# A change to a kernel

A Trainium2 kernel in raw Bass for eight cores. Each change is traced through the code before it is run; then its result is given, and at the end why.

## The inputs

From the reference program:

~~~python
kernel_name = 'mk_adj_preln_d1_adj_r2_3d3795'
_drawn_inputs = setup_inputs
def setup_inputs(seed: int=0):
    np.random.seed(seed)
    _w = jnp.asarray
    def _rec_inputs():
        import jax
        import jax.numpy as jnp
        _gk = jax.random.key(seed)
        x = -1.394e-06 + 0.9999 * jax.random.normal(jax.random.fold_in(_gk, 1), (8192, 256), jnp.float32)
        _a = jax.random.bernoulli(jax.random.fold_in(_gk, 2), 0.000488281, (8192, 8192))
        _a = jnp.logical_or(_a, jnp.swapaxes(_a, -1, -2))
        _a = jnp.logical_or(_a, jnp.eye(8192, dtype=bool))
        adj = _a.astype(jnp.int32)
        return (x, adj)
    x, adj = _rec_inputs()
    def _L0_gnn_setup():
        import jax, jax.numpy as jnp
        import numpy as np
        N = 4096
        IN_F = 256
        OUT_F = 256
        ALPHA = 0.2
        NEG_BIG = -9000000000000000.0
        key = jax.random.key(seed)
        k1, k2, k3, k4 = jax.random.split(key, 4)
        adjacency = jax.random.randint(k1, (N, N), 0, 2, dtype=jnp.int32)
        features = jax.random.normal(k2, (N, IN_F), dtype=jnp.float32)
        W = jax.random.normal(k3, (IN_F, OUT_F), dtype=jnp.float32) * (1.0 / np.sqrt(IN_F))
        attn = jax.random.normal(k4, (2 * OUT_F, 1), dtype=jnp.float32) * 0.05
        return {'adjacency': adjacency, 'features': features, 'W': W, 'attn': attn}
    _L0_gnn_all = _L0_gnn_setup()
    _L0_gnn_in = {k: v for k, v in _L0_gnn_all.items() if k in ('W', 'attn')}
    del _L0_gnn_all
    return {'x': x, 'adj': adj, 'L0_gnn_W': _L0_gnn_in['W'], 'L0_gnn_attn': _L0_gnn_in['attn']}
def setup_inputs(seed=0):
    import zlib
    import numpy as np
    out = dict(_drawn_inputs(seed))
    spreads = {}
    factors = {}
    for name, (base, spread) in spreads.items():
        noise = np.random.default_rng([zlib.crc32(name.encode()), seed]).standard_normal(out[name].shape)
        drawn = base * np.exp(spread * noise) if base else spread * noise
        out[name] = jnp.asarray(drawn.astype(out[name].dtype))
    for name, factor in factors.items():
        out[name] = (out[name] * factor).astype(out[name].dtype)
    return out
~~~

## The kernel

This version passes the check below. Parts that the changes do not touch are left out, as marked.

~~~python
import math
from contextlib import ExitStack
import numpy as np
import concourse.bass as bass
import concourse.mybir as mybir
FP32 = mybir.dt.float32
FP16 = mybir.dt.float16
BF16 = mybir.dt.bfloat16
I32 = mybir.dt.int32
ALU = mybir.AluOpType
ACT = mybir.ActivationFunctionType
AX = mybir.AxisListType
CORES = 8
PART = 128
N, F, O = 8192, 256, 256
ROWS = N // CORES
OWN = ROWS // PART
TILES = N // PART
GROUP = OWN
GROUPS = TILES // GROUP
KC = F // PART
PAIR = 2
PAIRS = TILES // PAIR
SLOPE = 0.2
LN_EPS = 1e-5
MASKED = 9e15
WEIGHT_SCALE = 64.0
VALUE_SCALE = 1024.0
SCORE_MOST = 5.9
SCORE_LEAST = -7.7
RDEN_MOST = 1.0
EDGE = 2.0 ** 96
REST_BITS = 13
X_RING, ADJ_RING, MASK_RING, WORD_RING, VALUE_RING = 2, 4, 6, 8, 3
MASK_LEAD = 4
HELD, HELD_BEFORE, HELD_BEFORE_FIRST = 5, 1, 3
BY_ACT = (2, 5) + (4,) * (GROUPS - 2)
ACT_OUTS = 4
NORM_STEPS = 2
PACK_STEPS = 3
WARM_FIRST, WARM_SECOND, WARM_THIRD = 12, 14, 8
CHUNK = 1024
CHUNKS = N // CHUNK
FOURS = TILES // 4
def build_program(nc):
    x_dram = nc.dram_tensor("x_nodes", [GROUPS, PART, GROUP, F], FP32, kind="ExternalInput").ap()
    adj_dram = nc.dram_tensor("adj_columns", [PAIRS, PART, PAIR, ROWS], I32, kind="ExternalInput").ap()
    adj_row_dram = nc.dram_tensor("adj_rows", [OWN, PART, N], I32, kind="ExternalInput").ap()
    w_dram = nc.dram_tensor("w_rows", [PART, KC, O], FP32, kind="ExternalInput").ap()
    score_dram = nc.dram_tensor("w_columns_attn", [PART, KC * F + 2 * KC], FP32, kind="ExternalInput").ap()
    out_dram = nc.dram_tensor("out_rows", [OWN, PART, O], FP32, kind="ExternalOutput").ap()
    s2_dram = nc.dram_tensor("s2_row", [TILES, PART], FP32, kind="Internal").ap()
    ctx = ExitStack()
    with ctx:
        def sb(name, shape, dt):
            return ctx.enter_context(nc.sbuf_tensor(name, shape, dt))
        def sem(name):
            return ctx.enter_context(nc.semaphore(name))
        ident = sb("ident", [PART, PART], FP32)
        ones = sb("ones", [PART, PART], FP32)
        neg_half = sb("neg_half", [PART, GROUP], FP32)
        ln_weight = sb("ln_weight", [PART, 1], FP32)
        ln_value = sb("ln_value", [PART, 1], FP32)
        w_sb = sb("w_sb", [PART, KC, O], FP32)
        score_sb = sb("score_sb", [PART, KC * F + 2 * KC], FP32)
        wT_sb = score_sb[:, 0:KC * F].rearrange("p (c f) -> p c f", c=KC)
        attn_col = score_sb[:, KC * F:].rearrange("p (c a) -> p c a", c=KC)
        wa_bc = sb("wa_bc", [PART, 2, F], FP32)
        x_own = sb("x_own", [PART, GROUP, F], FP32)
        stats = sb("stats", [PART, TILES, 6], FP32)
        mean_var = sb("mean_var", [PART, TILES, 2], FP32)
        sum_sq = sb("sum_sq", [PART, TILES], FP32)
        act_out = sb("act_out", [PART, ACT_OUTS, F], BF16)
        neg_mean = sb("neg_mean", [PART, TILES], FP32)
        var_eps = sb("var_eps", [PART, TILES], FP32)
        rstd = sb("rstd", [PART, TILES], FP32)
        raw_s2 = sb("raw_s2", [PART, TILES], FP32)
        s2_all = sb("s2_all", [PART, TILES], FP32)
        u_all = sb("u_all", [PART, TILES], FP32)
# ... lines 80 to 82 left out
        value_scale = sb("value_scale", [PART, TILES], FP32)
        raw_s1 = sb("raw_s1", [PART, OWN], FP32)
        s1_own = sb("s1_own", [PART, OWN], FP32)
        r_own = sb("r_own", [PART, OWN], FP32)
# ... lines 87 to 105 left out
        WORDS = {"x": X_RING * GROUP * F, "centred": 2 * GROUP * F, "adj": ADJ_RING * PAIR * ROWS,
                 "mask": MASK_RING * ROWS // 2, "word": WORD_RING * ROWS,
                 "value": VALUE_RING * GROUP * (F + 2)}
        GENERAL = TILES * F + 2 * N + 4 * CHUNK + 2 * 4 * PART
# ... lines 110 to 114 left out
        def part_of(name):
            return arena[:, start[name]:start[name] + WORDS[name]]
        x_ring = part_of("x").rearrange("p (b k f) -> p b k f", b=X_RING, k=GROUP)
# ... lines 118 to 123 left out
        HIGH, REST = 0, 1
        at = 0
        g_feat = arena[:, 0:TILES * F].rearrange("p (t f) -> p t f", t=TILES)
# ... lines 127 to 136 left out
        def high_half(words):
            return words.bitcast(FP16).rearrange("p (t two) -> p t two", two=2)[:, :, 1]
        def rest_half(words):
            return words.bitcast(FP16).rearrange("p (t two) -> p t two", two=2)[:, :, 0]
        acc = [ctx.enter_context(nc.psum_tensor(f"acc{t}", [PART, 512], FP32)) for t in range(OWN)]
        ps_r = [acc[0], acc[OWN // 2]]
        ps_wa = [acc[2][:, 0:F], acc[3][:, 0:F]]
# ... lines 144 to 146 left out
        attn_loaded = sem("attn_loaded")
        x_first = [sem(f"x_first{i}") for i in range(GROUP // 2)]
        x_loaded = [sem(f"x_loaded{i}") for i in range(X_RING)]
        adj_loaded = [sem(f"adj_loaded{i}") for i in range(ADJ_RING)]
        wa_done = sem("wa_done")
        wa_ready = sem("wa_ready")
# ... lines 153 to 159 left out
        centred_ready = sem("centred_ready")
        s1_dotted = sem("s1_dotted")
        s2_dotted = sem("s2_dotted")
# ... lines 163 to 193 left out
        g_x_loaded = sem("g_x_loaded")
# ... lines 195 to 219 left out
        def x_tile(j):
            return x_own[:, j, :] if j < GROUP else x_ring[:, (j // GROUP - 1) % X_RING, j % GROUP, :]
        def group_of(n):
            return slice(n * GROUP, (n + 1) * GROUP)
        def load_flag(eng):
            eng.wait_ge(over_ready, 1)
            return eng.value_load(over_any[0:1, 0:1], min_val=0, max_val=1)
        def in_general(eng, flag, hinted, general):
            eng.wait_ge(out_stored, 16 * OWN)
            name = f"general_{eng.engine.value}"
            eng.br_eq(flag, 0, on_true=name + "_end", on_false=name).branch_hint(hinted, "LikelyTaken")
            with nc.body(name, valid_engines=[eng.engine]):
                general()
                eng.br(name + "_end")
            nc.switch_bb(name + "_end")
        def act_measured(n):
            return sum(BY_ACT[:n])
        PARTS = ((0, GROUP // 2), (GROUP // 2, GROUP)) + tuple((n * GROUP, (n + 1) * GROUP) for n in range(1, GROUPS))
        PART_STARTS = {first: p for p, (first, _) in enumerate(PARTS)}
        def tiles_of(p):
            return slice(*PARTS[p])
        def last_part(n):
            return n + 1
        def chain_before(n):
            return n * NORM_STEPS + (n + 1 if n else 0) * PACK_STEPS
        def chain_normed(p):
            return p * PACK_STEPS + max(p, 1) * NORM_STEPS
        FIRST_STEPS = (GROUP - BY_ACT[0]) // 2
        VALUES_IN = ((0, 1), (2,), (3,), (4,), (5,), (6,), (7,), ())
        HIGHS_IN = ((0, 1, 2), (3,), (4,), (5,), (6,), (7,), (), ())
        ACT_MEASURED_IN = (((), (3,), (4,), (), (), (), (), ()),) \
            + (((0,), (1,), (2,), (3,), (), (), (), ()),) * (GROUPS - 1)
        MEASURED_IN = (((), (), (5,), (6, 7), (), (), (), ()),) \
            + (((4,), (5,), (6,), (7,), (), (), (), ()),) * (GROUPS - 1)
        OWN_DOTTED_BEFORE, OWN_DOTTED_AT = (4, 5), (6, 7)
        SCORED_AT, PACK_AT = 1, 2
        CENTRED_IN = ((), (), (), (0, 1), (2, 3), (4, 5), (6, 7), ())
        DOTTED_IN = ((), (), (), (), (0, 1), (2, 3), (4, 5), (6, 7))
        block = ctx.enter_context(nc.Block())
        @block.sync
        def _(sync):
            def load_x(n):
                if n - X_RING >= 1:
                    sync.wait_ge(centred_ready, (n - X_RING + 1) * GROUP)
                sync.dma_start(x_ring[:, (n - 1) % X_RING, :, :], x_dram[n]).then_inc(x_loaded[(n - 1) % X_RING], 16)
            def load_adj(m):
                if m >= ADJ_RING:
                    sync.wait_ge(mask_ready, (m - ADJ_RING + 1) * PAIR)
                sync.dma_start(adj_ring[:, m % ADJ_RING, :, :], adj_dram[m]).then_inc(adj_loaded[m % ADJ_RING], 16)
            for i in range(GROUP // 2):
                sync.dma_start(x_own[:, 2 * i:2 * i + 2, :], x_dram[0][:, 2 * i:2 * i + 2, :]).then_inc(x_first[i], 16)
            sync.dma_start(score_sb[:, :], score_dram).then_inc(attn_loaded, 16)
            load_x(1)
            load_adj(0)
            sync.dma_start(w_sb[:, :, :], w_dram).then_inc(w_loaded, 16)
            per_group = GROUP // PAIR
            for m in range(1, PAIRS):
                if m == PAIRS // 2:
                    hinted = sync.mark_branch_hint_location()
                load_adj(m)
                if m % per_group == 1 and 2 <= m // per_group + 1 < GROUPS:
                    load_x(m // per_group + 1)
            for t in range(OWN):
                if t == OWN - 1:
                    flag = load_flag(sync)
                sync.wait_ge(out_ready, t + 1)
                sync.dma_start(out_dram[t], out_rows[:, t, :]).then_inc(out_stored, 16)
            def general():
                for n in range(GROUPS):
                    sync.dma_start(g_feat[:, group_of(n), :], x_dram[n]).then_inc(g_x_loaded, 16)
                sync.wait_ge(g_s2T_ready, 1)
                sync.dma_start(s2_dram, s2T[:, :]).then_inc(g_s2_stored, 16)
                sync.wait_ge(g_s2_stored, 16)
                s2_row = s2_dram.rearrange("(one t) p -> one (t p)", one=1)
                sync.dma_start(g_s2, s2_row.to_broadcast([PART, N])).then_inc(g_s2_loaded, 16)
                for t in range(OWN):
                    for c in range(CHUNKS):
                        n = CHUNKS * t + c
                        if n:
                            sync.wait_ge(g_adj_read, n)
                        sync.dma_start(g_adj, adj_row_dram[t][:, c * CHUNK:(c + 1) * CHUNK]).then_inc(g_adj_loaded, 16)
                    sync.wait_ge(g_out_ready, t + 1)
                    sync.dma_start(out_dram[t], out_rows[:, 0, :]).then_inc(g_out_stored, 16)
                    sync.wait_ge(g_out_stored, 16 * t + 16)
            in_general(sync, flag, hinted, general)
        @block.gpsimd
        def _(pool):
# ... lines 307 to 319 left out
        def _(act):
            def make_mask(j):
                m = j // PAIR
                if j % PAIR == 0:
                    act.wait_ge(adj_loaded[m % ADJ_RING], 16 * (m // ADJ_RING + 1))
                if j >= MASK_RING:
                    act.wait_ge(word_ready, j - MASK_RING + 1)
                nc.scalar.activation(mask[:, j % MASK_RING, :], adj_ring[:, m % ADJ_RING, j % PAIR, :], ACT.Relu,
                                     scale=EDGE).then_inc(mask_ready, 1)
            def mean_by_act(n, k):
                if n == 0:
                    act.wait_ge(x_first[k // 2], 16)
                elif k == 0:
                    act.wait_ge(x_loaded[(n - 1) % X_RING], 16 * ((n - 1) // X_RING + 1))
                j, count = n * GROUP + k, act_measured(n) + k
                if count >= ACT_OUTS:
                    act.wait_ge(act_squares_ready, count - ACT_OUTS + 1)
                nc.scalar.activation(act_out[:, count % ACT_OUTS, :], x_tile(j), ACT.Copy, scale=-1.0 / F,
                                     accum_out=neg_mean[:, j:j + 1]).then_inc(act_mean_ready, 1)
            def squares_by_act(n, k):
                j, count = n * GROUP + k, act_measured(n) + k
                act.wait_ge(act_mean_ready, count + 1)
                nc.scalar.activation(act_out[:, count % ACT_OUTS, :], x_tile(j), ACT.Square, bias=neg_mean[:, j:j + 1],
                                     accum_out=sum_sq[:, j:j + 1]).then_inc(act_squares_ready, 1)
            def centre(n, k):
                if k < BY_ACT[n]:
                    act.wait_ge(act_mean_ready, act_measured(n) + k + 1)
                elif n == 0:
                    act.wait_ge(mean_ready, (k - BY_ACT[0]) // 2 + 1)
                elif k == BY_ACT[n]:
                    act.wait_ge(mean_ready, FIRST_STEPS + n)
                if n >= 2 and k == 0:
                    act.wait_ge(value_ready, (n - 1) * GROUP)
                j = n * GROUP + k
                nc.scalar.activation(centred[:, n % 2, k, :], x_tile(j), ACT.Relu, bias=neg_mean[:, j:j + 1]) \
                    .then_inc(centred_ready, 1)
            def exps(p):
                act.wait_ge(s2_ready, p + 1)
                nc.scalar.activation(u_all[:, tiles_of(p)], s2_all[:, tiles_of(p)], ACT.Exp,
                                     bias=ln_weight[:, 0:1], scale=1.0 - SLOPE).then_inc(exp_ready, 1)
                nc.scalar.activation(d_all[:, tiles_of(p)], s2_all[:, tiles_of(p)], ACT.Exp,
                                     bias=ln_value[:, 0:1], scale=SLOPE).then_inc(exp_ready, 1)
            def value_high(n, k):
                j = n * GROUP + k
                if j in PART_STARTS:
                    act.wait_ge(scale_ready, PART_STARTS[j] + 1)
                if n >= VALUE_RING:
                    act.wait_ge(word_used, j - VALUE_RING * GROUP + 1)
                nc.scalar.activation(values[:, n % VALUE_RING, k, HIGH, 0:F], centred[:, n % 2, k, :], ACT.Copy,
                                     scale=value_scale[:, j:j + 1]).then_inc(high_ready, 1)
            def keep_wa(a):
                act.wait_ge(wa_done, a + 1)
                nc.scalar.activation(wa_bc[:, a, :], ps_wa[a], ACT.Copy).then_inc(wa_ready, 1)
            def keep_r(half):
                rows = slice(half * ROWS // 2, (half + 1) * ROWS // 2)
                act.wait_ge(r_spread, half + 1)
                nc.scalar.activation(r_bc[:, rows], ps_r[half][:, :], ACT.Copy).then_inc(r_ready, 1)
            for k in range(BY_ACT[0]):
                mean_by_act(0, k)
            for k in range(BY_ACT[0]):
                squares_by_act(0, k)
            for k in range(GROUP):
                centre(0, k)
                if k == 5:
                    keep_wa(0)
            keep_wa(1)
            measured_before = BY_ACT[1] - sum(len(tiles) for tiles in ACT_MEASURED_IN[0])
            for k in range(measured_before):
                mean_by_act(1, k)
            for k in range(measured_before):
                squares_by_act(1, k)
            act.wait_ge(const_ready, 6)
            act.wait_ge(s1_ready, 1)
            nc.scalar.activation(r_own[:, :], s1_own[:, :], ACT.Exp, bias=ln_weight[:, 0:1], scale=SLOPE - 1.0) \
                .then_inc(r_exp_ready, 1)
            make_mask(0)
            exps(0)
            keep_r(0)
            value_high(0, 0)
            keep_r(1)
            value_high(0, 1)
            make_mask(1)
            for k in HIGHS_IN[0][2:]:
                value_high(0, k)
            for j in range(2, MASK_LEAD):
                make_mask(j)
            for g in range(GROUPS):
                n = g + 1
                if g == GROUPS // 2:
                    hinted = act.mark_branch_hint_location()
                for k in range(GROUP):
                    j = g * GROUP + k
                    if g == 0 and k == SCORED_AT:
                        exps(1)
                    if n < GROUPS:
                        for i in ACT_MEASURED_IN[g][k]:
                            mean_by_act(n, i)
                    for i in HIGHS_IN[k]:
# ... lines 418 to 428 left out
            def mean_of(t):
                act.wait_ge(rden_ready, t + 1)
                if t >= 2:
                    act.wait_ge(mean_T_done, t - 1)
                nc.scalar.activation(mean_rows[:, t % 2, :], acc[t][:, 0:F], ACT.Copy, scale=rden[:, t:t + 1]) \
                    .then_inc(mean_rows_ready, 1)
            def elu_neg(t):
                act.wait_ge(h_done, t + 1)
                if t >= 2:
                    act.wait_ge(out_ready, t - 1)
                nc.scalar.activation(neg_part[:, t % 2, :], acc[t][:, F:F + O], ACT.Relu, scale=-1.0) \
                    .then_inc(neg_ready, 1)
            def elu_exp(t):
                act.wait_ge(neg_ready, t + 1)
                nc.scalar.activation(exp_part[:, t % 2, :], neg_part[:, t % 2, :], ACT.Exp, scale=-1.0) \
                    .then_inc(exp_part_ready, 1)
            for t in range(OWN + 1):
                if t < OWN:
                    mean_of(t)
                if t > 0:
                    elu_neg(t - 1)
                    elu_exp(t - 1)
            flag = load_flag(act)
            def general():
                act.wait_ge(g_x_loaded, 16 * GROUPS)
                act.wait_ge(g_shift_ready, 1)
                for j in range(TILES):
                    last = nc.scalar.activation(g_feat[:, j, :], g_feat[:, j, :], ACT.Relu, bias=shift[:, j:j + 1],
                                                scale=rstd[:, j:j + 1])
                last.then_inc(g_feat_ready, 1)
                for t in range(OWN):
                    act.wait_ge(g_max_ready, t + 1)
                    nc.scalar.activation(g_score, g_score, ACT.Exp, bias=neg_max[:, 1:2], accum_out=g_den[:, 0:1]) \
                        .then_inc(g_w_ready, 1)
                    act.wait_ge(g_h_done, t + 1)
                    nc.scalar.activation(neg_part[:, 0, :], acc[3][:, 0:O], ACT.Relu, scale=-1.0) \
                        .then_inc(g_neg_ready, 1)
                    act.wait_ge(g_neg_ready, t + 1)
                    nc.scalar.activation(exp_part[:, 0, :], neg_part[:, 0, :], ACT.Exp, scale=-1.0) \
                        .then_inc(g_exp_ready, 1)
            in_general(act, flag, hinted, general)
        @block.vector
        def _(dve):
            def measure(n, k):
                j = n * GROUP + k
                if n == 0 and k % 2 == 0:
                    dve.wait_ge(x_first[k // 2], 16)
                if n > 0 and k == BY_ACT[n]:
                    dve.wait_ge(x_loaded[(n - 1) % X_RING], 16 * ((n - 1) // X_RING + 1))
                nc.vector.bn_stats(stats[:, j, :], x_tile(j)).then_inc(stats_done, 1)
            def means(first, end, step):
                groups_begun = (end - 1) // GROUP + 1
                dve.wait_ge(stats_done, end - act_measured(groups_begun))
                for j in range(first, end):
                    last = nc.vector.bn_aggr(mean_var[:, j, :], stats[:, j, :])
                last.then_inc(aggregated, 1)
                dve.wait_ge(aggregated, step + 1)
                nc.vector.tensor_scalar(neg_mean[:, first:end], mean_var[:, first:end, 0], -1.0, None, ALU.mult) \
                    .then_inc(mean_ready, 1)
            def means_of_group(n):
                means(n * GROUP + BY_ACT[n], (n + 1) * GROUP, FIRST_STEPS + n - 1)
            def norm_step(n, i):
                g = group_of(n)
                act_tiles = slice(n * GROUP, n * GROUP + BY_ACT[n])
                dve_tiles = slice(n * GROUP + BY_ACT[n], (n + 1) * GROUP)
                if i == 0:
                    dve.wait_ge(act_squares_ready, act_measured(n + 1))
                elif i == 1:
                    dve.wait_ge(aggregated, FIRST_STEPS + n)
                else:
                    dve.wait_ge(chain_step, chain_before(n) + i)
                if i == 0:
                    op = nc.vector.tensor_scalar(var_eps[:, act_tiles], sum_sq[:, act_tiles], 1.0 / F, LN_EPS,
                                                 ALU.mult, ALU.add)
                elif i == 1:
                    op = nc.vector.tensor_scalar(var_eps[:, dve_tiles], mean_var[:, dve_tiles, 1], LN_EPS, None,
                                                 ALU.add)
                op.then_inc(chain_step, 1)
            def dot(n, k, a, raw, dotted, place):
                j = n * GROUP + k
                dve.wait_ge(centred_ready, j + 1)
                nc.vector.scalar_tensor_tensor(out=dot_out[:, place, :], in0=centred[:, n % 2, k, :], scalar=1.0,
                                               in1=wa_bc[:, a, :], op0=ALU.mult, op1=ALU.mult,
                                               accum_out=raw[:, j:j + 1]).then_inc(dotted, 1)
            def dot_s2(n, k):
                if n == 0:
                    dve.wait_ge(s1_dotted, k + 1)
                else:
                    dve.wait_ge(s2_dotted, (n - 1) * GROUP + k + 1)
                dot(n, k, 1, raw_s2, s2_dotted, k)
            def finish_s2(p):
                dve.wait_ge(s2_dotted, PARTS[p][1])
                dve.wait_ge(rstd_ready, max(p, 1))
                nc.vector.tensor_tensor(s2_all[:, tiles_of(p)], raw_s2[:, tiles_of(p)], rstd[:, tiles_of(p)],
                                        ALU.mult).then_inc(s2_ready, 1)
            def cut(high, whole):
                return nc.vector.tensor_scalar(high.bitcast(I32), whole.bitcast(I32), REST_BITS, REST_BITS,
                                               ALU.logical_shift_right, ALU.logical_shift_left)
            def pack(p):
                tiles = tiles_of(p)
                n, k = PARTS[p][0] // GROUP, PARTS[p][0] % GROUP
                column = values[:, n % VALUE_RING, k:k + PARTS[p][1] - PARTS[p][0], :, F]
                dve.wait_ge(exp_ready, 2 * p + 2)
                cut(u_high[:, tiles], u_all[:, tiles]).then_inc(chain_step, 1)
                nc.vector.tensor_tensor(value_scale[:, tiles], rstd[:, tiles], d_all[:, tiles], ALU.mult) \
                    .then_inc(scale_ready, 1)
                if n >= VALUE_RING:
                    dve.wait_ge(word_used, (n - VALUE_RING + 1) * GROUP)
                nc.vector.tensor_copy(column[:, :, HIGH], d_all[:, tiles]).then_inc(chain_step, 1)
                dve.wait_ge(chain_step, chain_normed(p) + 1)
                nc.vector.tensor_copy(high_half(u_word[:, tiles]), u_high[:, tiles]).then_inc(u_word_ready, 1)
                nc.vector.tensor_tensor(rest_half(u_word[:, tiles]), u_all[:, tiles], u_high[:, tiles], ALU.subtract) \
                    .then_inc(u_word_ready, 1)
# ... lines 542 to 544 left out
            def value_rest(n, k):
                j = n * GROUP + k
                if j in PART_STARTS:
                    dve.wait_ge(chain_step, chain_normed(PART_STARTS[j]) + PACK_STEPS)
                dve.wait_ge(high_ready, j + 1)
                nc.vector.scalar_tensor_tensor(out=values[:, n % VALUE_RING, k, REST, 0:F],
                                               in0=centred[:, n % 2, k, :], scalar=value_scale[:, j:j + 1],
                                               in1=values[:, n % VALUE_RING, k, HIGH, 0:F],
                                               op0=ALU.mult, op1=ALU.subtract).then_inc(value_ready, 1)
            def weigh(j, rows=slice(0, ROWS), ready=word_ready):
                if j in PART_STARTS:
                    dve.wait_ge(u_word_ready, 2 * PART_STARTS[j] + 2)
                dve.wait_ge(mask_ready, j + 1)
                if j >= WORD_RING:
                    dve.wait_ge(word_used, j - WORD_RING + 1)
                nc.vector.scalar_tensor_tensor(out=word[:, j % WORD_RING, rows], in0=r_bc[:, rows],
                                               scalar=u_word[:, j:j + 1], in1=mask[:, j % MASK_RING, rows],
                                               op0=ALU.max, op1=ALU.min).then_inc(ready, 1)
            def dot_s1(k):
                if k == 0:
                    dve.wait_ge(wa_ready, 1)
                dot(0, k, 0, raw_s1, s1_dotted, k)
            for i in range(FIRST_STEPS):
                first = BY_ACT[0] + 2 * i
                measure(0, first)
                measure(0, first + 1)
                if i > 0:
                    means(first - 2, first, i - 1)
            means(GROUP - 2, GROUP, FIRST_STEPS - 1)
            for i in range(NORM_STEPS):
                norm_step(0, i)
            for k in range(GROUP):
                dot_s1(k)
            dve.wait_ge(s1_dotted, GROUP)
            dve.wait_ge(rstd_ready, 1)
            nc.vector.tensor_tensor(s1_own[:, :], raw_s1[:, :], rstd[:, 0:OWN], ALU.mult).then_inc(s1_ready, 1)
            dve.wait_ge(wa_ready, 2)
            dot_s2(0, 0)
            dot_s2(0, 1)
            dve.wait_ge(r_exp_ready, 1)
            cut(r_high[:, :], r_own[:, :]).then_inc(r_high_ready, 1)
            dot_s2(0, 2)
            dve.wait_ge(r_high_ready, 1)
            nc.vector.tensor_copy(high_half(r_word[:, :]), r_high[:, :]).then_inc(r_word_ready, 1)
            nc.vector.tensor_tensor(rest_half(r_word[:, :]), r_own[:, :], r_high[:, :], ALU.subtract) \
                .then_inc(r_word_ready, 1)
# ... lines 591 to 595 left out
            def last_scores(n):
                for i in DOTTED_IN[GROUP - 1]:
                    dot_s2(n, i)
                finish_s2(last_part(n))
            for g in range(GROUPS):
                n = g + 1
                more = n < GROUPS
# ... lines 603 to 637 left out
            def denominator(t):
                dve.wait_ge(row_summed, t + 1)
                nc.vector.reciprocal(rden[:, t:t + 1], acc[t][:, F:F + 1]).then_inc(rden_ready, 1)
            def keep_T(t):
                dve.wait_ge(mean_T_done, t + 1)
                if t >= 2:
                    dve.wait_ge(h_done, t - 1)
                nc.vector.tensor_copy(mean_T[:, t % 2, :], acc[t][:, 0:KC * PART]).then_inc(mean_T_ready, 1)
            def add_x(t):
                dve.wait_ge(neg_ready, t + 1)
                nc.vector.scalar_tensor_tensor(out=x_plus[:, t % 2, :], in0=acc[t][:, F:F + O], scalar=0.0,
                                               in1=x_own[:, t, :], op0=ALU.max, op1=ALU.add).then_inc(x_plus_ready, 1)
            def finish_rows(t):
                dve.wait_ge(x_plus_ready, t + 1)
                dve.wait_ge(exp_part_ready, t + 1)
                nc.vector.scalar_tensor_tensor(out=out_rows[:, t, :], in0=exp_part[:, t % 2, :], scalar=-1.0,
                                               in1=x_plus[:, t % 2, :], op0=ALU.add, op1=ALU.add).then_inc(out_ready, 1)
            def check_scores():
                nc.vector.tensor_reduce(extremes[:, 0:1], s2_all[:, :], op=ALU.max, axis=AX.X).then_inc(check_step, 1)
                nc.vector.tensor_reduce(extremes[:, 1:2], s2_all[:, :], op=ALU.min, axis=AX.X).then_inc(check_step, 1)
                nc.vector.tensor_reduce(extremes[:, 2:3], s1_own[:, :], op=ALU.min, axis=AX.X).then_inc(check_step, 1)
                dve.wait_ge(check_step, 3)
                for i, limit, op in ((0, SCORE_MOST, ALU.is_le), (1, SCORE_LEAST, ALU.is_ge),
                                     (2, -SCORE_MOST, ALU.is_ge)):
                    nc.vector.tensor_scalar(within[:, i:i + 1], extremes[:, i:i + 1], limit, None, op) \
                        .then_inc(check_step, 1)
            def check_rows():
                dve.wait_ge(rden_ready, OWN)
                nc.vector.tensor_reduce(extremes[:, 3:4], rden[:, :], op=ALU.max, axis=AX.X).then_inc(check_step, 1)
                dve.wait_ge(check_step, 7)
                nc.vector.tensor_scalar(within[:, 3:4], extremes[:, 3:4], RDEN_MOST, None, ALU.is_le) \
                    .then_inc(check_step, 1)
                dve.wait_ge(check_step, 8)
                nc.vector.tensor_reduce(all_within[:, :], within[:, :], op=ALU.min, axis=AX.X).then_inc(within_ready, 1)
            dve.wait_ge(s2_ready, len(PARTS))
            check_scores()
            for t in range(OWN):
# ... lines 675 to 690 left out
            def general():
                nc.vector.tensor_tensor(shift[:, :], neg_mean[:, :], rstd[:, :], ALU.mult).then_inc(g_shift_ready, 1)
                dve.wait_ge(g_s2T_done, 1)
                nc.vector.tensor_copy(s2T[:, :], acc[1][0:TILES, 0:PART]).then_inc(g_s2T_ready, 1)
                dve.wait_ge(g_s2_loaded, 16)
                def scores(t, c):
                    n = CHUNKS * t + c
                    columns = slice(c * CHUNK, (c + 1) * CHUNK)
                    dve.wait_ge(g_adj_loaded, 16 * n + 16)
                    if n:
                        dve.wait_ge(g_step, 3 * n)
                    if c == 0 and t > 0:
                        dve.wait_ge(g_summed, FOURS * t)
                    nc.vector.tensor_scalar(g_edge, g_adj, 0.0, 0.5, ALU.is_gt, ALU.subtract).then_inc(g_adj_read, 1)
                    nc.vector.tensor_scalar(g_raw, g_s2[:, columns], s1_own[:, t:t + 1], None, ALU.add) \
                        .then_inc(g_step, 1)
                    dve.wait_ge(g_step, 3 * n + 1)
                    nc.vector.scalar_tensor_tensor(out=g_leaky, in0=g_raw, scalar=SLOPE, in1=g_raw, op0=ALU.mult,
                                                   op1=ALU.max).then_inc(g_step, 1)
                    dve.wait_ge(g_step, 3 * n + 2)
                    dve.wait_ge(g_adj_read, n + 1)
                    nc.vector.scalar_tensor_tensor(out=g_score[:, columns], in0=g_edge, scalar=2 * MASKED, in1=g_leaky,
                                                   op0=ALU.mult, op1=ALU.min).then_inc(g_step, 1)
                for t in range(OWN):
                    for c in range(CHUNKS):
                        scores(t, c)
                    dve.wait_ge(g_step, 3 * CHUNKS * (t + 1))
                    nc.vector.tensor_reduce(neg_max[:, 0:1], g_score, op=ALU.max, axis=AX.X).then_inc(g_top_ready, 1)
                    dve.wait_ge(g_top_ready, t + 1)
                    nc.vector.tensor_scalar(neg_max[:, 1:2], neg_max[:, 0:1], -1.0, None, ALU.mult) \
                        .then_inc(g_max_ready, 1)
                    for q in range(FOURS):
                        dve.wait_ge(g_wT_done, FOURS * t + q + 1)
                        if FOURS * t + q >= 2:
                            dve.wait_ge(g_summed, FOURS * t + q - 1)
                        nc.vector.tensor_copy(g_wT[:, q % 2, :], acc[1 + q % 2][:, :]).then_inc(g_wT_ready, 1)
                    dve.wait_ge(g_w_ready, t + 1)
                    nc.vector.reciprocal(g_den[:, 1:2], g_den[:, 0:1]).then_inc(g_rden_ready, 1)
                    dve.wait_ge(g_rden_ready, t + 1)
                    dve.wait_ge(g_summed, FOURS * (t + 1))
                    nc.vector.tensor_scalar(mean_rows[:, 0, :], acc[0][:, 0:F], g_den[:, 1:2], None, ALU.mult) \
                        .then_inc(g_mean_ready, 1)
                    dve.wait_ge(g_meanT_done, t + 1)
                    nc.vector.tensor_copy(mean_T[:, 0, :], acc[3][:, 0:KC * PART]).then_inc(g_meanT_ready, 1)
                    dve.wait_ge(g_neg_ready, t + 1)
                    nc.vector.scalar_tensor_tensor(out=x_plus[:, 0, :], in0=acc[3][:, 0:O], scalar=0.0,
                                                   in1=x_own[:, t, :], op0=ALU.max, op1=ALU.add).then_inc(g_xp_ready, 1)
                    dve.wait_ge(g_xp_ready, t + 1)
                    dve.wait_ge(g_exp_ready, t + 1)
                    if t > 0:
                        dve.wait_ge(g_out_stored, 16 * t)
                    nc.vector.scalar_tensor_tensor(out=out_rows[:, 0, :], in0=exp_part[:, 0, :], scalar=-1.0,
                                                   in1=x_plus[:, 0, :], op0=ALU.add, op1=ALU.add) \
                        .then_inc(g_out_ready, 1)
            in_general(dve, flag, hinted, general)
        @block.tensor
        def _(pe):
            def keep_clock_up(n):
                for _ in range(n):
                    nc.tensor.matmul(acc[OWN - 1][:, 0:PART], ones[:, :], ones[:, :], start=True, stop=True)
            pe.wait_ge(const_ready, 1)
            keep_clock_up(WARM_FIRST)
            pe.wait_ge(attn_loaded, 16)
            for a in range(2):
                for c in range(KC):
                    last = nc.tensor.matmul(ps_wa[a],
                                            attn_col[:, c, a:a + 1].to_broadcast([PART, PART]), wT_sb[:, c, :],
                                            start=(c == 0), stop=(c == KC - 1))
                last.then_inc(wa_done, 1)
            keep_clock_up(WARM_SECOND)
            pe.wait_ge(const_ready, 6)
# ... lines 762 to 799 left out
            def transpose_means(t):
                pe.wait_ge(mean_rows_ready, t + 1)
                for c in range(KC):
                    last = nc.tensor.transpose(acc[t][:, c * PART:(c + 1) * PART],
                                               mean_rows[:, t % 2, c * PART:(c + 1) * PART], ident[:, :])
                last.then_inc(mean_T_done, 1)
            def apply_w(t):
                if t == 0:
                    pe.wait_ge(w_loaded, 16)
                pe.wait_ge(mean_T_ready, t + 1)
                for c in range(KC):
                    last = nc.tensor.matmul(acc[t][:, F:F + O], mean_T[:, t % 2, c * PART:(c + 1) * PART],
                                            w_sb[:, c, :], start=(c == 0), stop=(c == KC - 1))
                last.then_inc(h_done, 1)
            def add_held(t, first, end):
                for j in range(TILES - HELD + first, TILES - HELD + end):
                    if t == 0:
                        pe.wait_ge(word_ready, j + 1)
                        pe.wait_ge(value_ready, j + 1)
                    last = add(j, t)
                if end == HELD:
                    last.then_inc(row_summed, 1)
# ... lines 822 to 834 left out
            def general():
                nc.tensor.transpose(acc[1][0:TILES, 0:PART], s2_all[:, :], ident[:, :]).then_inc(g_s2T_done, 1)
                pe.wait_ge(g_s2T_ready, 1)
                pe.wait_ge(g_feat_ready, 1)
                def transpose_w(t, q):
                    if FOURS * t + q >= 2:
                        pe.wait_ge(g_wT_ready, FOURS * t + q - 1)
                    for j in range(4):
                        at = (4 * q + j) * PART
                        last = nc.tensor.transpose(acc[1 + q % 2][:, j * PART:(j + 1) * PART], g_score[:, at:at + PART],
                                                   ident[:, :])
                    last.then_inc(g_wT_done, 1)
                for t in range(OWN):
                    pe.wait_ge(g_w_ready, t + 1)
                    if t > 0:
                        pe.wait_ge(g_mean_ready, t)
                    transpose_w(t, 0)
                    for q in range(FOURS):
                        if q + 1 < FOURS:
                            transpose_w(t, q + 1)
                        pe.wait_ge(g_wT_ready, FOURS * t + q + 1)
                        for j in range(4):
                            node = 4 * q + j
                            last = nc.tensor.matmul(acc[0][:, 0:F], g_wT[:, q % 2, j * PART:(j + 1) * PART],
                                                    g_feat[:, node, :], start=(node == 0), stop=(node == TILES - 1))
                        last.then_inc(g_summed, 1)
                    pe.wait_ge(g_mean_ready, t + 1)
                    if t > 0:
                        pe.wait_ge(g_out_ready, t)
                    for c in range(KC):
                        last = nc.tensor.transpose(acc[3][:, c * PART:(c + 1) * PART],
                                                   mean_rows[:, 0, c * PART:(c + 1) * PART], ident[:, :])
                    last.then_inc(g_meanT_done, 1)
                    pe.wait_ge(g_meanT_ready, t + 1)
                    for c in range(KC):
                        last = nc.tensor.matmul(acc[3][:, 0:O], mean_T[:, 0, c * PART:(c + 1) * PART], w_sb[:, c, :],
                                                start=(c == 0), stop=(c == KC - 1))
                    last.then_inc(g_h_done, 1)
            in_general(pe, flag, hinted, general)
def kernel(x, adj, L0_gnn_W, L0_gnn_attn):
    import concourse.bacc as bacc
    from concourse.bass_utils import run_bass_kernel_spmd
    x, adj = np.asarray(x), np.asarray(adj)
    w, attn = np.asarray(L0_gnn_W), np.asarray(L0_gnn_attn)
    w_rows = np.ascontiguousarray(w.reshape(KC, PART, O).transpose(1, 0, 2))
    w_columns = w.T.reshape(KC, PART, F).transpose(1, 0, 2).reshape(PART, KC * F)
    attn_columns = attn.reshape(2, KC, PART).transpose(2, 1, 0).reshape(PART, 2 * KC)
    w_columns_attn = np.ascontiguousarray(np.concatenate([w_columns, attn_columns], axis=1))
    in_maps = []
    for core in range(CORES):
        own = slice(core * ROWS, (core + 1) * ROWS)
        nodes = np.roll(np.arange(N), -core * ROWS)
        adj_own = adj[own][:, nodes]
        in_maps.append({
            "x_nodes": np.ascontiguousarray(x[nodes].reshape(GROUPS, GROUP, PART, F).transpose(0, 2, 1, 3)),
            "adj_columns": np.ascontiguousarray(adj_own.T.reshape(PAIRS, PAIR, PART, ROWS).transpose(0, 2, 1, 3)),
            "adj_rows": np.ascontiguousarray(adj_own.reshape(OWN, PART, N)),
            "w_rows": w_rows, "w_columns_attn": w_columns_attn,
        })
    nc = bacc.Bacc("TRN2", target_bir_lowering=False, num_devices=CORES)
    build_program(nc)
    res = run_bass_kernel_spmd(nc, in_maps, core_ids=list(range(CORES)))
    return np.concatenate([res.results[core]["out_rows"].reshape(ROWS, O) for core in range(CORES)])
~~~

## The check

Each version is built for the chip and then run in the instruction-level simulator with its race detector on. The run must end, and the outputs must be finite and agree with the reference within bounds. A version can fail by a data race, a semaphore race, a deadlock, NaN or inf, wrong values, a read of memory that it has not written, or a refusal by the build. The simulator fills memory that was never written with NaN and refuses most reads of bytes that still belong to an earlier tile.

## Change 1, to the kernel above

~~~diff
--- before.py
+++ after.py
@@ -38,12 +38,13 @@
 ACT_OUTS = 4
 NORM_STEPS = 2
 PACK_STEPS = 3
-WARM_FIRST, WARM_SECOND, WARM_THIRD = 12, 14, 8
+WARM_FIRST, WARM_SECOND, WARM_THIRD = 20, 12, 6
 CHUNK = 1024
 CHUNKS = N // CHUNK
 FOURS = TILES // 4
 def build_program(nc):
-    x_dram = nc.dram_tensor("x_nodes", [GROUPS, PART, GROUP, F], FP32, kind="ExternalInput").ap()
+    x_own_dram = nc.dram_tensor("x_own_pairs", [GROUP // 2, PART, 2, F], FP32, kind="ExternalInput").ap()
+    x_dram = nc.dram_tensor("x_nodes", [GROUPS - 1, PART, GROUP, F], FP32, kind="ExternalInput").ap()
     adj_dram = nc.dram_tensor("adj_columns", [PAIRS, PART, PAIR, ROWS], I32, kind="ExternalInput").ap()
     adj_row_dram = nc.dram_tensor("adj_rows", [OWN, PART, N], I32, kind="ExternalInput").ap()
     w_dram = nc.dram_tensor("w_rows", [PART, KC, O], FP32, kind="ExternalInput").ap()
@@ -65,7 +66,7 @@
         score_sb = sb("score_sb", [PART, KC * F + 2 * KC], FP32)
         wT_sb = score_sb[:, 0:KC * F].rearrange("p (c f) -> p c f", c=KC)
         attn_col = score_sb[:, KC * F:].rearrange("p (c a) -> p c a", c=KC)
-        wa_bc = sb("wa_bc", [PART, 2, F], FP32)
+        wa_bc = sb("wa_bc", [PART, F], FP32)
         x_own = sb("x_own", [PART, GROUP, F], FP32)
         stats = sb("stats", [PART, TILES, 6], FP32)
         mean_var = sb("mean_var", [PART, TILES, 2], FP32)
@@ -247,7 +248,7 @@
         FIRST_STEPS = (GROUP - BY_ACT[0]) // 2
         VALUES_IN = ((0, 1), (2,), (3,), (4,), (5,), (6,), (7,), ())
         HIGHS_IN = ((0, 1, 2), (3,), (4,), (5,), (6,), (7,), (), ())
-        ACT_MEASURED_IN = (((), (3,), (4,), (), (), (), (), ()),) \
+        ACT_MEASURED_IN = (((0, 1), (2, 3), (4,), (), (), (), (), ()),) \
             + (((0,), (1,), (2,), (3,), (), (), (), ()),) * (GROUPS - 1)
         MEASURED_IN = (((), (), (5,), (6, 7), (), (), (), ()),) \
             + (((4,), (5,), (6,), (7,), (), (), (), ()),) * (GROUPS - 1)
@@ -261,19 +262,19 @@
             def load_x(n):
                 if n - X_RING >= 1:
                     sync.wait_ge(centred_ready, (n - X_RING + 1) * GROUP)
-                sync.dma_start(x_ring[:, (n - 1) % X_RING, :, :], x_dram[n]).then_inc(x_loaded[(n - 1) % X_RING], 16)
+                sync.dma_start(x_ring[:, (n - 1) % X_RING, :, :], x_dram[n - 1]).then_inc(x_loaded[(n - 1) % X_RING], 16)
             def load_adj(m):
                 if m >= ADJ_RING:
                     sync.wait_ge(mask_ready, (m - ADJ_RING + 1) * PAIR)
                 sync.dma_start(adj_ring[:, m % ADJ_RING, :, :], adj_dram[m]).then_inc(adj_loaded[m % ADJ_RING], 16)
-            for i in range(GROUP // 2):
-                sync.dma_start(x_own[:, 2 * i:2 * i + 2, :], x_dram[0][:, 2 * i:2 * i + 2, :]).then_inc(x_first[i], 16)
-            sync.dma_start(score_sb[:, :], score_dram).then_inc(attn_loaded, 16)
+            for i in range(2):
+                sync.dma_start(x_own[:, 2 * i:2 * i + 2, :], x_own_dram[i]).then_inc(x_first[i], 16)
+            load_adj(0)
             load_x(1)
-            load_adj(0)
+            load_adj(1)
             sync.dma_start(w_sb[:, :, :], w_dram).then_inc(w_loaded, 16)
             per_group = GROUP // PAIR
-            for m in range(1, PAIRS):
+            for m in range(2, PAIRS):
                 if m == PAIRS // 2:
                     hinted = sync.mark_branch_hint_location()
                 load_adj(m)
@@ -285,8 +286,10 @@
                 sync.wait_ge(out_ready, t + 1)
                 sync.dma_start(out_dram[t], out_rows[:, t, :]).then_inc(out_stored, 16)
             def general():
-                for n in range(GROUPS):
-                    sync.dma_start(g_feat[:, group_of(n), :], x_dram[n]).then_inc(g_x_loaded, 16)
+                for i in range(GROUP // 2):
+                    sync.dma_start(g_feat[:, 2 * i:2 * i + 2, :], x_own_dram[i]).then_inc(g_x_loaded, 16)
+                for n in range(1, GROUPS):
+                    sync.dma_start(g_feat[:, group_of(n), :], x_dram[n - 1]).then_inc(g_x_loaded, 16)
                 sync.wait_ge(g_s2T_ready, 1)
                 sync.dma_start(s2_dram, s2T[:, :]).then_inc(g_s2_stored, 16)
                 sync.wait_ge(g_s2_stored, 16)
@@ -367,32 +370,28 @@
                     act.wait_ge(word_used, j - VALUE_RING * GROUP + 1)
                 nc.scalar.activation(values[:, n % VALUE_RING, k, HIGH, 0:F], centred[:, n % 2, k, :], ACT.Copy,
                                      scale=value_scale[:, j:j + 1]).then_inc(high_ready, 1)
-            def keep_wa(a):
-                act.wait_ge(wa_done, a + 1)
-                nc.scalar.activation(wa_bc[:, a, :], ps_wa[a], ACT.Copy).then_inc(wa_ready, 1)
+            def keep_wa():
+                act.wait_ge(wa_done, 2)
+                nc.scalar.activation(wa_bc[:, :], ps_wa[1], ACT.Copy).then_inc(wa_ready, 1)
             def keep_r(half):
                 rows = slice(half * ROWS // 2, (half + 1) * ROWS // 2)
                 act.wait_ge(r_spread, half + 1)
                 nc.scalar.activation(r_bc[:, rows], ps_r[half][:, :], ACT.Copy).then_inc(r_ready, 1)
+            act.dma_start(score_sb[:, :], score_dram).then_inc(attn_loaded, 16)
+            for i in range(2, GROUP // 2):
+                act.dma_start(x_own[:, 2 * i:2 * i + 2, :], x_own_dram[i]).then_inc(x_first[i], 16)
             for k in range(BY_ACT[0]):
                 mean_by_act(0, k)
             for k in range(BY_ACT[0]):
                 squares_by_act(0, k)
             for k in range(GROUP):
                 centre(0, k)
-                if k == 5:
-                    keep_wa(0)
-            keep_wa(1)
-            measured_before = BY_ACT[1] - sum(len(tiles) for tiles in ACT_MEASURED_IN[0])
-            for k in range(measured_before):
-                mean_by_act(1, k)
-            for k in range(measured_before):
-                squares_by_act(1, k)
+            keep_wa()
+            make_mask(0)
             act.wait_ge(const_ready, 6)
             act.wait_ge(s1_ready, 1)
             nc.scalar.activation(r_own[:, :], s1_own[:, :], ACT.Exp, bias=ln_weight[:, 0:1], scale=SLOPE - 1.0) \
                 .then_inc(r_exp_ready, 1)
-            make_mask(0)
             exps(0)
             keep_r(0)
             value_high(0, 0)
@@ -450,7 +449,7 @@
                     elu_exp(t - 1)
             flag = load_flag(act)
             def general():
-                act.wait_ge(g_x_loaded, 16 * GROUPS)
+                act.wait_ge(g_x_loaded, 16 * (GROUPS - 1 + GROUP // 2))
                 act.wait_ge(g_shift_ready, 1)
                 for j in range(TILES):
                     last = nc.scalar.activation(g_feat[:, j, :], g_feat[:, j, :], ACT.Relu, bias=shift[:, j:j + 1],
@@ -504,18 +503,18 @@
                     op = nc.vector.tensor_scalar(var_eps[:, dve_tiles], mean_var[:, dve_tiles, 1], LN_EPS, None,
                                                  ALU.add)
                 op.then_inc(chain_step, 1)
-            def dot(n, k, a, raw, dotted, place):
+            def dot(n, k, wa, raw, dotted, place):
                 j = n * GROUP + k
                 dve.wait_ge(centred_ready, j + 1)
                 nc.vector.scalar_tensor_tensor(out=dot_out[:, place, :], in0=centred[:, n % 2, k, :], scalar=1.0,
-                                               in1=wa_bc[:, a, :], op0=ALU.mult, op1=ALU.mult,
+                                               in1=wa, op0=ALU.mult, op1=ALU.mult,
                                                accum_out=raw[:, j:j + 1]).then_inc(dotted, 1)
             def dot_s2(n, k):
                 if n == 0:
                     dve.wait_ge(s1_dotted, k + 1)
                 else:
                     dve.wait_ge(s2_dotted, (n - 1) * GROUP + k + 1)
-                dot(n, k, 1, raw_s2, s2_dotted, k)
+                dot(n, k, wa_bc[:, :], raw_s2, s2_dotted, k)
             def finish_s2(p):
                 dve.wait_ge(s2_dotted, PARTS[p][1])
                 dve.wait_ge(rstd_ready, max(p, 1))
@@ -562,8 +561,8 @@
                                                op0=ALU.max, op1=ALU.min).then_inc(ready, 1)
             def dot_s1(k):
                 if k == 0:
-                    dve.wait_ge(wa_ready, 1)
-                dot(0, k, 0, raw_s1, s1_dotted, k)
+                    dve.wait_ge(wa_done, 1)
+                dot(0, k, ps_wa[0], raw_s1, s1_dotted, k)
             for i in range(FIRST_STEPS):
                 first = BY_ACT[0] + 2 * i
                 measure(0, first)
@@ -578,7 +577,7 @@
             dve.wait_ge(s1_dotted, GROUP)
             dve.wait_ge(rstd_ready, 1)
             nc.vector.tensor_tensor(s1_own[:, :], raw_s1[:, :], rstd[:, 0:OWN], ALU.mult).then_inc(s1_ready, 1)
-            dve.wait_ge(wa_ready, 2)
+            dve.wait_ge(wa_ready, 1)
             dot_s2(0, 0)
             dot_s2(0, 1)
             dve.wait_ge(r_exp_ready, 1)
@@ -886,7 +885,8 @@
         nodes = np.roll(np.arange(N), -core * ROWS)
         adj_own = adj[own][:, nodes]
         in_maps.append({
-            "x_nodes": np.ascontiguousarray(x[nodes].reshape(GROUPS, GROUP, PART, F).transpose(0, 2, 1, 3)),
+            "x_own_pairs": np.ascontiguousarray(x[own].reshape(GROUP // 2, 2, PART, F).transpose(0, 2, 1, 3)),
+            "x_nodes": np.ascontiguousarray(x[nodes[ROWS:]].reshape(GROUPS - 1, GROUP, PART, F).transpose(0, 2, 1, 3)),
             "adj_columns": np.ascontiguousarray(adj_own.T.reshape(PAIRS, PAIR, PART, ROWS).transpose(0, 2, 1, 3)),
             "adj_rows": np.ascontiguousarray(adj_own.reshape(OWN, PART, N)),
             "w_rows": w_rows, "w_columns_attn": w_columns_attn,
~~~

### Trace

1. Hunks, in order.
 - Warm-up counts become 20/12/6. New input `x_own_pairs` has shape [4,128,2,256] and `x_nodes` becomes [7,128,8,256].
 - `wa_bc` shrinks from [128,2,256] to [128,256].
 - `ACT_MEASURED_IN[0]` becomes (0,1),(2,3),(4).
 - Sync: `load_x` indexes `n-1`, only pairs 0 and 1 of `x_own` load here, the adj/x order changes, and the loop starts at 2.
 - Sync general: four pair loads plus seven group loads.
 - ACT: `keep_wa` once, from acc[3]. ACT issues the score DMA and `x_first[2..3]`. The pre-measuring block is removed and `make_mask(0)` moves up.
 - ACT general: `g_x_loaded` threshold.
 - DVE: `dot` takes an operand, `dot_s1` reads `ps_wa[0]` (acc[2]) after `wa_done`, and `wa_ready` is waited at 1.
 - Host: the two arrays are built.

2. Does the host layout match? GROUP=8 and ROWS=1024. `x[own]` is 1024x256, reshaped to (4,2,128,256) and transposed to (4,128,2,256), which is the declared shape. Pair i, member b is tile 2i+b, and the DMA writes `x_own[:, 2*i:2*i+2]`. `nodes[:ROWS]` after the roll by -core*1024 equals `own`, so the node order agrees. `nodes[ROWS:]` holds 7168 nodes and reshapes to (7,8,128,256). Group n lives at index n-1: n=1 reads 0 and n=7 reads 6. In bounds.

3. Sync trips. Is a load lost by starting at m=2? `load_adj(0)` and `load_adj(1)` are explicit. The old m=1 trip met `m % 4 == 1`, but `2 <= 1//4+1` is false, so it loaded no x. m=5 still gives `load_x(2)`, m=9 `load_x(3)`, m=25 `load_x(7)`; m=29 gives 8, excluded. m=4 waits `mask_ready` 2 and m=5 waits 4. ACT makes masks 0..3 before its group loop without needing x group 2. m=31 waits 56, as before. The order adj0, x1, adj1, w has no wait in it.

4. ACT-issued DMAs. SP and ACT both may issue plain DMAs (Trainium skill, "DMA: Bandwidth & Descriptors"). The order between the two queues is not relied on: each `x_first[i]` has one DMA and reaches 16. ACT means of tiles 0,1 wait `x_first[0]`. DVE measures tiles 2..7 and waits `x_first[1]`, `[2]`, `[3]` at even k. ACT `centre(0,k)` for k=2,3 waits `mean_ready` 1, for 4,5 waits 2, for 6,7 waits 3; each follows a DVE measure that already waited for that pair. The score load still raises `attn_loaded` to 16, which PE waits for. These DMAs precede every ACT wait, so nothing can hold them back.

5. The direct PSUM read. Operands are `in0=centred` (SBUF) and `in1=acc[2][:,0:256]` (PSUM) with immediate scalar 1.0. The Trainium skill's PSUM page allows at most one tensor input from PSUM for a VectorE instruction, and there is exactly one here. The read is fp32 and outputs stay in SBUF. Both are [128,256].

6. Is acc[2] written before the read? PE's a=0 group ends with `wa_done` 1 on its last matmul, and `dot_s1(0)` waits for 1. The second increment comes from the same in-order PE stream, so value 1 can only mean a=0 is complete. A semaphore race is not present.

7. Bank collisions during the eight dots. The page warns that two engines on one bank and quadrant collide, even at other addresses. PE next writes acc[3], then `keep_clock_up` writes acc[7]. ACT `keep_wa` reads acc[3] only after `wa_done` 2. `ps_r` is acc[0] and acc[4]. Each acc tensor is 512 fp32, a whole bank. So nothing printed touches acc[2] at that time.

8. When does PE next need acc[2]? Lines 762 to 799 and `add` are left out. The printed dependency: DVE executes `dve.wait_ge(s1_dotted, GROUP)` before producing `s1_own`, `r_high`, `r_word` or any word from `weigh`. Products entering `add` depend on those words, so row sums in acc[2] follow the reads. The acc[3] read by ACT precedes `keep_r`, whose `r_bc` DVE needs to make words. An unseen wait on `wa_ready` at 2 would now never be met, since only one increment remains; the printed waits on it are both at 1 or removed (`dot_s1` now uses `wa_done`), and the rest is not guessed.

9. `wa_bc` consumers: `dot_s2` passes `wa_bc[:, :]`, written from `ps_wa[1]`, the second attention half. The old index was a=1, so the values are the same. `wa_ready` reaches 1 after `keep_wa`, and DVE waits 1 before the first `dot_s2`. `dot_s2(0,k)` still waits `s1_dotted` for `dot_out` place k.

10. Startup cycle? ACT runs mean/square 0,1, then the centres, which need `mean_ready` 1..3. DVE produces all three before `norm_step(0,0)`, whose wait is `act_squares_ready` 2, already supplied. `keep_wa` waits only for PE. `make_mask(0)` waits `adj_loaded[0]`, fed by an early sync DMA with no wait. Then ACT waits `s1_ready`, needing centres and `wa_done`. No cycle. Mask order 0,1,2,3 is kept.

11. Removed pre-measurement. Old: 5-2=3 tiles before the loop, then 3 and 4. New lists contain 0..4 once each. `mean_by_act(1,0)` carries the `x_loaded[0]` wait of 16 and now runs at step 0, ahead of the others. Counts are 2..6. Counts 2 and 3 need no ring wait; count 4 needs squares 1 and count 5 needs squares 2, both met by group 0. Count 6 at step 2 needs squares 3, the square of group 1 tile 0.

12. Is that square issued by then? The squares' position is in left-out lines 418 to 428. Count 6 has slack: it asks only for tile 0's square, two steps after its mean. Steady groups measure one tile per step: there count c asks for c-3, the square belonging to the mean three steps earlier. A square issued with its own step, or one step late, satisfies both. Slots 2,3,0,1,2 show the reuse is guarded by the same wait.

13. Later consumers: `CENTRED_IN` begins group 1 centring at step 3, after the step 2 mean of tile 4. Its wait for k=4 is `act_mean_ready` 7, reached. `norm_step(1,0)` needs `act_squares_ready` 7. The last tile remains in step 2 as before, so the final producer is no later in the step order. Step 1 `exps(1)` stays before the means, and the moved means wait on no DVE result.

14. General path: four increments plus seven give 11*16=176, equal to `16 * (GROUPS - 1 + GROUP // 2)`. All 64 tiles of `g_feat` are written. The wait asks for the full sum, so partial completions cannot satisfy it.

15. Forecast: no printed line leads to a fault. The riskiest new access is DVE reading acc[2] directly. Its arrival is closed by `dve.wait_ge(wa_done, 1)` and its release by `dve.wait_ge(s1_dotted, GROUP)` ahead of everything that feeds PE's sums. The remaining doubt lies in the left-out PE and squares lines. A pass is expected.

Verdict before the run: it passes the check (chance of passing: 88 in 100).

### Result

The version passed the check. It also gave the right result on a Trainium2 chip.

## Why change 1 passed

A near version failed with a data race:

~~~text
PsumBankConflict: PSUM bank conflict (core 0): DVE READ(acc3) and the earlier Activation READ(acc3) both use PSUM bank 3, partitions 0-31, and nothing orders them: the earlier instruction is Activation instruction #16 and engine DVE is only synchronized with Activation instructions through #15.
Prior Instruction I-380 : ACT Activation wait:S[wa_done]>=2 out=[dt.float32@wa_bc_set:[[256, 128], [1, 256]]] in=[dt.float32@acc3_set:[[512, 128], [1, 256]], 0, 1, 0] func=ActivationFunctionType.Copy  update:S[wa_ready]++1
[cut]
~~~

From that version to this one:

~~~diff
--- before.py
+++ after.py
@@ -515,8 +515,5 @@
                 else:
                     dve.wait_ge(s2_dotted, (n - 1) * GROUP + k + 1)
-                kept = n > 0 or k not in range(OWN_DOTTED_AT[0])
-                if kept:
-                    dve.wait_ge(wa_ready, 1)
-                dot(n, k, wa_bc[:, :] if kept else ps_wa[1], raw_s2, s2_dotted, k)
+                dot(n, k, wa_bc[:, :], raw_s2, s2_dotted, k)
             def finish_s2(p):
                 dve.wait_ge(s2_dotted, PARTS[p][1])
@@ -581,5 +578,5 @@
             dve.wait_ge(rstd_ready, 1)
             nc.vector.tensor_tensor(s1_own[:, :], raw_s1[:, :], rstd[:, 0:OWN], ALU.mult).then_inc(s1_ready, 1)
-            dve.wait_ge(wa_done, 2)
+            dve.wait_ge(wa_ready, 1)
             dot_s2(0, 0)
             dot_s2(0, 1)
~~~

The easiest place to break was PSUM bank 3. ACT copies it in `keep_wa` through `ps_wa[1]` once `wa_done` is 2, and DVE needs the same product for `dot_s2`. Here DVE executes `dve.wait_ge(wa_ready, 1)` first and passes `wa_bc[:, :]`, an SBUF copy. It never reads acc[3] in the start-up, and the data is known to have landed.

The near version set `kept` false for n = 0 and k in `range(OWN_DOTTED_AT[0])`, which is 0 to 5. It passed `ps_wa[1]` behind `dve.wait_ge(wa_done, 2)`. That wait orders DVE after PE only. ACT's copy is released by the same count, so both engines may read acc3 together. The message names this pair: a DVE read against I-380, which waits for `S[wa_done]>=2`, with DVE synchronised only through Activation instruction #15.

The deciding rule comes from the message and from the Trainium skill's PSUM page: two engines may not use one bank and quadrant unordered, reads against reads included.

The remaining direct read, `ps_wa[0]` in acc[2], has no ACT reader in the printed start-up. `dve.wait_ge(wa_done, 1)` orders it after PE's first group, and `dve.wait_ge(s1_dotted, GROUP)` finishes it before `s1_own` is formed.

The trace in hindsight. The forecast was right. Step 7 and step 9 decide it together: ACT alone reads acc[3], and DVE takes `wa_bc` after `wa_ready` reaches 1.

Step 12 is false in "the square belonging to the mean three steps earlier". Value c-3 is reached by the square of count c-4, four counts earlier. With four ACT tiles per group that is the same tile of the previous group, eight steps earlier.

Steps 8 and 12 rested partly on left-out lines. The result settles their open doubts: no unseen wait needs `wa_ready` at 2, PE's later writes to acc[2] are ordered, and the squares come early enough for count 6. Step 15 ranks acc[2] as riskiest; the near run shows acc[3] was the closer danger.

To carry over. When a VectorE operand moves from an SBUF copy to the PSUM tile behind it, check every other engine that reads that bank. A wait on the TensorE producer does not order two readers released by the same count.
